# A change to a kernel

A Trainium2 kernel in Tile. Each change is traced through the code before it is run; then its result is given, and at the end why.

## The inputs

From the reference program:

~~~python
kernel_name = 'mk_gnn_preln_d1_gnn_r8_0cdbfd'
_drawn_inputs = setup_inputs
def setup_inputs(seed: int=0):
    np.random.seed(seed)
    _w = jnp.asarray
    def _rec_inputs():
        import jax
        import jax.numpy as jnp
        _gk = jax.random.key(seed)
        x = -0.0008691 + 1 * jax.random.normal(jax.random.fold_in(_gk, 1), (6250, 128), jnp.float32)
        _s = jax.random.randint(jax.random.fold_in(_gk, 2), (100000,), 0, 6250, jnp.int32)
        _d = jax.random.randint(jax.random.fold_in(_gk, 3), (100000,), 0, 6250, jnp.int32)
        _loop = jnp.arange(6250, dtype=jnp.int32)
        src = jnp.concatenate([_s, _d, _loop])
        dst = jnp.concatenate([_d, _s, _loop])
        _o = jnp.argsort(dst, stable=True)
        src = src[_o]
        dst = dst[_o]
        return (x, src, dst)
    x, src, dst = _rec_inputs()
    def _L0_gnn_setup():
        import jax, jax.numpy as jnp
        import numpy as np
        N_NODES = 1250
        N_EDGES = 80000
        IN_CH = 128
        OUT_CH = 128
        key = jax.random.key(seed)
        k1, k2, k3, k4 = jax.random.split(key, 4)
        x = jax.random.normal(k1, (N_NODES, IN_CH), dtype=jnp.float32)
        edge_index = jax.random.randint(k2, (2, N_EDGES), 0, N_NODES, dtype=jnp.int64)
        bound = 1.0 / np.sqrt(2 * IN_CH)
        W = jax.random.uniform(k3, (OUT_CH, 2 * IN_CH), dtype=jnp.float32, minval=-bound, maxval=bound)
        b = jax.random.uniform(k4, (OUT_CH,), dtype=jnp.float32, minval=-bound, maxval=bound)
        return {'x': x, 'W': W, 'b': b, 'edge_index': edge_index}
    _L0_gnn_all = _L0_gnn_setup()
    _L0_gnn_in = {k: v for k, v in _L0_gnn_all.items() if k in ('W', 'b')}
    del _L0_gnn_all
    return {'x': x, 'src': src, 'dst': dst, 'L0_gnn_W': _L0_gnn_in['W'], 'L0_gnn_b': _L0_gnn_in['b']}
def setup_inputs(seed=0):
    import zlib
    import numpy as np
    out = dict(_drawn_inputs(seed))
    spreads = {}
    factors = {}
    for name, (base, spread) in spreads.items():
        noise = np.random.default_rng([zlib.crc32(name.encode()), seed]).standard_normal(out[name].shape)
        drawn = base * np.exp(spread * noise) if base else spread * noise
        out[name] = jnp.asarray(drawn.astype(out[name].dtype))
    for name, factor in factors.items():
        out[name] = (out[name] * factor).astype(out[name].dtype)
    return out
~~~

## The kernel

This version passes the check below. Parts that the changes do not touch are left out, as marked.

~~~python
import math
from contextlib import ExitStack
import concourse.bass as bass
import concourse.tile as tile
from concourse import mybir
from concourse.masks import make_identity
F32 = mybir.dt.float32
F32R = mybir.dt.float32r
F16 = mybir.dt.float16
BF16 = mybir.dt.bfloat16
I32 = mybir.dt.int32
I16 = mybir.dt.int16
AF = mybir.ActivationFunctionType
ALU = mybir.AluOpType
PSUM = bass.MemoryType.PSUM
DRAM = bass.MemoryType.DRAM
P = 128
FMAX = float.fromhex("0x1.fffffep+127")
FMAXR = float.fromhex("0x1.ffep+127")
VMAX = 1.0e30
WMAX = 1.0e30
EPS = 1e-5
MAGIC = 12582912.0
L = 125
LD = 49
WIN = 1792
NBLK = WIN // P
HWIN = 1024
SH = 41
# ... lines 30 to 36 stand in the diff
LEAD = 20
AHEAD = 36
# ... lines 39 to 45 stand in the diff
DB = PB + 13
H = NBLK // 2
def divisor_near(n, target, most):
    return min((d for d in range(1, most + 1) if n % d == 0), key=lambda d: abs(d - target))
def gnn_kernel(tc, x, src, dst, W, b, out):
    nc = tc.nc
    N, C = x.shape
    E = src.shape[0]
    Q = N // L
    assert C == P and Q * L == N and Q <= 50 and P * LD >= N and E >= 2 * HWIN and N < 1 << DB - PB
    KROW = 50
    GQ = 10
    NG = GR // U
    assert GR % U == 0 and GR + OV <= ST and NS <= ST and 2 * WIN <= 1 << PB
    STEP = round(E * LD / N)
    LASTD = N - (P - 1) * LD
    PARTS = ((0, 112), (112, L))
    deg = E / N
    near = [min(max(round((P * i + P / 2) / deg - WN / 2), 0), LD - WN) for i in range(NBLK)]
    DPARTS = ((0, 4, 126), (4, 8, 162), (8, 12, 196), (12, 16, 234), (16, 20, 268), (20, 24, 298), (24, 28, 320), (28, 32, 350),
              (32, LD, GR + 1))
    LATED = DPARTS[-1][0]
    SG = Q - MG
    V = nc.vector
    G_ = nc.gpsimd
    A_ = nc.scalar
    T_ = nc.tensor
    S_ = nc.sync
    NPAD = P * LD
    LN_ = P // TL * TL
    NT_LAST = P - LN_
    NL = N - LN_ * LD
    RB = 2 * LD
    def at(ap, offset, pattern):
        return bass.AP(tensor=ap.tensor, offset=ap.offset + offset, ap=pattern)
    def gather(o, table, idx, behind=None):
        i = G_.indirect_dma_start(out=o, out_offset=None, in_=table,
                                  in_offset=bass.IndirectOffsetOnAxis(ap=idx, axis=0))
        if behind is not None:
            tc.add_manual_dep(i.ins, behind.ins.name,
                              mybir.DependencyInfo(mybir.DependencyClass.Sync, mybir.DependencyReason.DATA))
    def iota(o, pattern, base, mult):
        G_.iota(o, pattern=pattern, base=base, channel_multiplier=mult, allow_small_or_imprecise_dtypes=True)
    with ExitStack() as ctx:
        const = ctx.enter_context(tc.tile_pool(name="const", bufs=1))
        dram = ctx.enter_context(tc.tile_pool(name="dram", bufs=1, space=DRAM))
        Bt = dram.tile([NPAD, C], F32, name="Bt")
        LE = dram.tile([NT_LAST * LD, 1], I32, name="LE")
        SC = dram.tile([2, 1], I32, name="SC")
        LT = dram.tile([P * ST, 1], I32, name="LT")
        M = dram.tile([P * (GR + 2), C], F32, name="M")
        M_v = M.rearrange("(k p) c -> p k c", p=P)
        bad = const.tile([1, 1], I32, name="bad")
        ident = const.tile([P, P], F32, name="ident")
        wT = const.tile([P, 2 * C], F32, name="wT")
        bb = const.tile([L, C], F32, name="bb")
        eps = const.tile([L, 1], F32, name="eps")
        with ExitStack() as body:
            body.enter_context(tc.manual_schedule())
            keep = body.enter_context(tc.tile_pool(name="keep", bufs=1))
            identb = keep.tile([P, P], BF16, name="identb")
            Bp = keep.tile([L + 1, 2, Q, C], F32R, name="Bp")
            Sel = keep.tile([P, Q, L + 1], F16, name="Sel")
            acc = keep.tile([P, Q * (L + 1)], F32, name="acc")
            X = keep.tile([P, Q * C], F32, name="X")
            IQ = keep.tile([P, Q], BF16, name="IQ")
            IW = keep.tile([P, WN, 2], BF16, name="IW")
            IL = keep.tile([P, NBLK, LD], BF16, name="IL")
            nlo = keep.tile([P, NBLK], F32, name="nlo")
            T3 = keep.tile([P, 4, WIN], BF16, name="T3")
            TD, TV = (T3[:, i].rearrange("p (r t) -> p r t", t=2) for i in range(2))
            TQ = T3[:, 2:].rearrange("p i r -> p (i r)").rearrange("p (r t) -> p r t", t=2)
            Vb = [keep.tile([P, 512], F16, name=f"Vb{i}") for i in range(2)]
            Vf = [keep.tile([P, 512], F16, name=f"Vf{i}") for i in range(2)]
            zero = keep.tile([P, 2 * C], BF16, name="zero")
            ridx = keep.tile([P, GR], I32, name="ridx")
            slim = keep.tile([P, GR], F32, name="slim")
            lane_dl = keep.tile([P, NS], I32, name="lane_dl")
            badc = keep.tile([P, 32], F32, name="badc")
            ones = keep.tile([P, P], F32, name="ones")
# ... lines 126 to 151 left out
            def gather_row(behind=None):
                k = state["gathered"]
                if k < GR:
# ... lines 155 to 177 left out
            for u_ in (1, 0):
                homes[u_] = []
                for w_ in (SQ, WN):
                    n_ = units[u_][1] * w_ * NBLK
                    h_ = early_b[:, at_:at_ + n_]
                    homes[u_].append(h_.rearrange("p (r w) -> p r w", w=w_) if w_ == SQ else
# ... lines 184 to 187 left out
            def pieces(u_):
                l0, nl = units[u_]
                OHQ, OHD = homes[u_]
# ... lines 191 to 214 left out
            def mats(u_, a, z):
                l0, nl = units[u_]
                t, off = divmod(l0, TL)
                n = cols[t]
                if off == 0 and a == 0:
                    if t > 0:
                        pvs[t] = loop["ps_v"].tile([P, 512], F32, name="pv")
                OHQ, OHD = homes[u_]
                pv = pvs[t][:, :n].rearrange("q (l d) -> q l d", d=LD)
                for j in range(a, min(z, nl // 2 * NBLK)):
                    l, i = j // NBLK * 2, j % NBLK
                    r = (l // 2 * NBLK + i) * 2
                    w = OHQ[:, r:r + 2].rearrange("p s q -> p (s q)")
                    r = (l // 2 * H + i // 2) * 2
                    m = OHD[:, r:r + 2, :, i % 2]
                    if l0 + l + 2 < P:
                        todo = ((pv[:, off + l:off + l + 2, near[i]:near[i] + WN], m),)
                    else:
                        todo = ((pv[:, off + l, near[i]:near[i] + WN], m[:, 0]),
                                (pv[:, off + l + 1], loop["OHL"][:, i]))
                    for o, m in todo:
                        T_.matmul(o, w, m, start=off + j == 0, stop=True, skip_group_check=True)
            def square(t):
# ... lines 238 to 241 left out
                for j in range(2):
                    src_ = pv[SQ * j:SQ * j + Q, :, j]
                    k0, k1 = SQ * j, SQ * j + Q
                    ops.append((v[:Q, :, j], src_, AF.Identity, shift_u[k0:k1]))
                    ops.append((v[SQ:SQ + Q, :, j], src_, AF.Square, shift_f[k0:k1]))
                ops.append((Vf[t % 2][:Q, :n], Vb[t % 2][:Q, :n], AF.Identity, shift_v[:Q, 1:]))
                ops.append((Vf[t % 2][SQ:SQ + Q, :n], Vb[t % 2][:Q, :n], AF.Square, shift_v[:Q, :1]))
# ... lines 249 to 254 left out
            with ExitStack() as pre:
# ... lines 256 to 316 left out
                for a, z, o in ((0, MG, -SG), (MG, SG, MG), (SG, Q, 0)):
# ... lines 318 to 421 left out
                for r in range(2):
                    S_.dma_start(Bp[L:L + 1, r, :SG].bitcast(F32), at(frow, r * C, [list(frow.ap[0]), [0, SG], [1, C]]))
                    S_.dma_start(Bp[L:L + 1, r, SG:].bitcast(F32), at(frow, C, [list(frow.ap[0]), [0, MG], [1, C]]))
                S_.dma_start(M_v[:, 0], none)
                for j, w_ in enumerate((swin, dwin)):
# ... lines 427 to 463 left out
                def apart():
                    V.tensor_copy(bs[:, :P], spread.pop("p")[:1, :P])
# ... lines 466 to 475 left out
                NP_ = Q // 2
                steps = [dict() for _ in range(NP_)]
# ... lines 478 to 512 left out
                def remainder(k):
                    pm = steps[k].pop("pm")
# ... lines 515 to 524 left out
                for k in range(NP_ + 2):
                    for f, n in ((turn, k), (product, k - 1), (first_b, k - 1), (remainder, k - 2), (staged, k - 1)):
                        if 0 <= n < NP_:
                            micro.append((n if f is turn else -1, lambda f=f, n=n: f(n),
                                          {turn: 0.25, product: 1.02, remainder: 0.13}.get(f, 0.0)))
                def ln(n):
                    for _ in range(min(n, len(micro))):
# ... lines 532 to 534 left out
                        micro.pop(0)[1]()
# ... lines 536 to 570 left out
                def count(w, e=None, first=False, last=False):
# ... lines 572 to 578 left out
                    queue.append(mm)
                    return e
                def flush(keep_):
                    while len(queue) > keep_:
                        queue.pop(0)()
# ... lines 584 to 606 left out
                V.tensor_scalar(count(negb, first=True), qn, 2.0 * MG, None, op0=ALU.is_lt)
# ... lines 608 to 624 left out
                for g, i in ((1, -1), (2, 4), (3, 9), (4, 14)):
                    q0, qh, q1 = g * GQ, g * GQ + GQ // 2, g * GQ + GQ
                    if g > 1:
                        among[i].append(lambda a=q0, z=qh: moments(a, z))
                    among[i + 1].append(lambda a=qh, z=q1: moments(a, z))
                    among[i + 2].append(lambda g=g, a=q0, z=q1: later.__setitem__(g, scales(a, z)))
                    among[i + 4].append(lambda g=g: settled(g))
# ... lines 632 to 640 left out
                for j in range(Q // GQ):
# ... lines 642 to 644 left out
                    among[(0, 1, 4, 8, 12)[j]].append(put_x)
                for i in range(10):
                    among[24 + i].append(lambda i=i: sels(i))
                for i, lag in enumerate(lags):
# ... lines 649 to 691 left out
                def spread_a():
                    p = spread.pop("n")
                    V.tensor_scalar_add(rows[:, 0, :P], p[:1, :P], -float(GR))
# ... lines 695 to 698 left out
                    V.scalar_tensor_tensor(rows[:, 3, :P], lrow, float(GR - OV - ST), rows[:, 3, :P], op0=ALU.add, op1=ALU.add)
                    V.tensor_scalar_max(rows[:, 3, :P], rows[:, 3, :P], 0.0)
                    V.tensor_scalar(badc[:1, 3:4], rows[:, 1, P + 1:P + 2], 0.0, None, op0=ALU.is_gt)
                def spread_c():
                    p = spread["c"] = ps_m.tile([P, 512], F32, name="pm")
                    for j, (r, o) in enumerate(((3, 0), (1, 1), (1, 2))):
                        T_.matmul(p[:, j:j + 1], rows[:, r, o:o + P], ones[:1, :1], start=True, stop=True)
                def spread_b():
                    p = spread.pop("c")
                    V.tensor_copy(cols_, p[:, :1])
                    V.tensor_copy(over_, p[:, 1:2])
                    V.tensor_scalar(lim, over_, -1.0, float(GR), op0=ALU.mult, op1=ALU.add)
# ... lines 711 to 723 left out
                def turned(t, h, *todo):
                    pt = dup.rearrange("p (j l) -> p j l", l=P)
                    a, z = ((0, 8), (8, NBLK))[h]
                    for j in range(a, z):
                        if t is TD:
                            T_.matmul(pt[:, j], one_b[:1], near_b[:1, j:j + 1].to_broadcast([1, P]), start=True, stop=False)
                        for m, (e, w) in enumerate(todo):
# ... lines 731 to 755 left out
                def build(u_):
                    for f in pieces(u_):
                        paced(f())
                    mats(u_, 0, UL * NBLK)
# ... lines 760 to 764 left out
                def clear(o):
                    A_.copy(o[:, :, Q:], zero[:, :SQ - Q].rearrange("p (o n) -> p o n", o=1).to_broadcast([P, o.shape[1], SQ - Q]))
                def clear_early(u_):
                    clear(homes[u_][0])
# ... lines 769 to 773 left out
                rest = {i: [] for i in range(12)}
                both = [(t, h, todo) for t, todo in ((TD, ((dlc, identb),)), (TV, ((vm, identb), (low, negL))),
                                                     (TQ, ((dups, sgI), (name, halfI)))) for h in (0, 1)]
                turns = [lambda t=t, h=h, todo=todo: turned(t, h, *todo) for t, h, todo in both]
                rest[0] += [spread_0, spread_a, lambda: rest_of(3, lambda: kept(1024), lambda: kept(1536), turns[0]), spread_c]
                rest[1] += [spread_b, lambda: rest_of(3, *turns[1:4]), lambda: rest_of(-(-len(micro) // 5), *turns[4:])]
                rest[5] += [load_first]
                rest[6] += [lambda: clear_early(0), lambda: own_last(0), lambda: own_last(1), lambda: own_last(2),
                            lambda: own_last(3), lambda: clear_early(1)]
                rest[7] += [begin_rows, lambda: build(0), lambda: A_.activation(scrap, less, AF.Copy, accum_out=badc[:, 0:1])]
                rest[8] += [lambda: build(1), first_own] + [lambda j=j: feats(0, j) for j in range(6)]
                for i in range(11):
                    step = pass_(i)
                    if i > 7:
                        paced(step)
                    for f in rest[i]:
                        f()
                tail_ = mask[:, :NS]
                V.tensor_scalar(tail_, kk, nres, float(63 << DB), op0=ALU.is_gt, op1=ALU.mult)
                V.tensor_tensor(pk[:, :NS], pk[:, :NS], tail_, ALU.bitwise_or)
                S_.dma_start(LT.rearrange("(p s) o -> p (s o)", p=P), pk[:, :ST])
                assert state["gathered"] < LEAD
                while state["gathered"] < LEAD:
                    gather_row()
                first, part, moved, sd = (X.bitcast(I32)[:, GB * U * C + j * OV:GB * U * C + (j + 1) * OV + (j == 3)]
                                          for j in range(4))
                V.tensor_copy(part, pk[:, GR - OV:GR])
                V.tensor_scalar(ridx[:, R0:GR - OV], pk[:, R0:GR - OV], PB, (1 << DB - PB) - 1, op0=ALU.logical_shift_right,
                                op1=ALU.bitwise_and)
                V.tensor_scalar(lane_dl, pk[:, :NS], DB, None, op0=ALU.logical_shift_right)
                gather(first, LT[:, :], cols_[:, 0:1])
                V.tensor_scalar(moved, kk[:, :OV], ovm, None, op0=ALU.is_gt)
                def limits(s, dl):
                    n_ = s.shape[-1]
                    V.tensor_tensor(s, dl[:, 1:n_ + 1], dl[:, :n_], ALU.is_equal)
                    V.tensor_scalar(s, s, -0.5, FMAX, op0=ALU.add, op1=ALU.mult)
                limits(slim[:, 1:GR - OV], lane_dl)
                V.tensor_copy(sd[:, :1], lane_dl[:, GR - OV - 1:GR - OV])
                dl_b = dlc.rearrange("p (b s) -> p b s", s=P)
                V.tensor_copy(edge[:, 0], dl_b[:, :, 0])
                V.tensor_scalar(edge[:, 1], dl_b[:, :, P - 1], float(LD), 1.0 - WN, op0=ALU.min, op1=ALU.add)
                S_.dma_start(bb, at(b, 0, [[0, L], [1, C]]))
            with ExitStack() as main:
                Rp = main.enter_context(tc.tile_pool(name="Rp", bufs=1))
                R = Rp.tile([P, LD, C], F32, name="R")
                mid = ExitStack()
                hot = mid.enter_context(tc.tile_pool(name="hot", bufs=1))
                ohp = mid.enter_context(tc.tile_pool(name="ohp", bufs=6))
                two = mid.enter_context(tc.tile_pool(name="two", bufs=2))
                ps_z = mid.enter_context(tc.tile_pool(name="ps_z", bufs=3, space=PSUM))
                ps_s = mid.enter_context(tc.tile_pool(name="ps_s", bufs=2, space=PSUM))
                ps_v = mid.enter_context(tc.tile_pool(name="ps_v", bufs=1, space=PSUM))
                OHQs = [hot.tile([P, m * NBLK, SQ], BF16, name=f"OHQ{m}") for m in (UL, TL - UL)]
                OHDs = [hot.tile([P, m * H, WN, 2], BF16, name=f"OHD{m}") for m in (UL, TL - UL)]
                loop["OHL"] = hot.tile([P, NBLK, LD], BF16, name="OHL")
                loop["ps_v"] = ps_v
                for u_ in range(2, len(units)):
                    homes[u_] = (OHQs[u_ % 2], OHDs[u_ % 2])
                own_b = {}
                def load_own(t):
                    c0 = tiles[t][0] * LD
                    nb = cols[t] // 98
                    own_b[t] = two.tile([98, 5, C], F32, name="ownb", bufs=1)
                    S_.dma_start(own_b[t][:, :nb], Bt[c0:c0 + cols[t]].rearrange("(k r) c -> r k c", r=98))
                def put_own(t):
                    c0 = tiles[t][0] * LD
                    z = ps_z.tile([P, 512], F32, name="z")
                    for k in range(cols[t] // 98):
                        T_.transpose(z[:, k * 98:k * 98 + 98], own_b[t][:, k], ident[:98, :98])
                    A_.copy(acc[:, c0:c0 + cols[t]], z[:, :cols[t]])
                spare_x = X[:, GB * U * C + 4 * OV + 2:]
                plan = {}
                between = []
                fill = {"most": 6}
                tm = {"pe": 0.0, "dve": 0.0, "act": 0.0, "pool": 0.0}
                land = [0.0] * LEAD
                def spend(e, t, after=0.0):
                    tm[e] = max(tm[e], after) + t
                    return tm[e]
                def at_pair(p, i, f, pe=0.0, act=0.0, dve=0.0):
# ... lines 854 to 861 stand in the diff
                    if p % 2 == 0:
                        for u_, i, due_ in ((p + 3, 0, 9), (p + 4, 10, 23)):
                            if u_ < len(units):
                                costs = (0.62, 0.62, 0.59, 0.59, 0.68, 0.68) if units[u_][1] == UL else (0.43, 0.43, 0.41, 0.41, 0.48, 0.48)
                                at_pair(p, i, lambda u_=u_, costs=costs: (between.extend(zip(pieces(u_), costs)), fill.update(most=6)))
                                for j in range(due_ - 5, due_ + 1):
                                    at_pair(p, j, lambda n=due_ - j: fill.update(most=n))
                for t in range(NT - 1):
                    at_pair(2 * t, 1, lambda t=t: load_own(t + 1))
                    at_pair(2 * t + 1, 4, lambda t=t: put_own(t + 1), pe=0.42, act=0.57)
                def moments_known():
                    for v, op, o in ((VMAX, ALU.is_lt, badc[:L, 16:17]), (-VMAX, ALU.is_gt, badc[:L, 17:18])):
                        V.tensor_scalar(fl[:L, :Q], mv[:, :, 1], v, None, op0=op, op1=ALU.add, accum_out=o)
                        V.tensor_scalar(o, o, -1.0, float(Q), op0=ALU.mult, op1=ALU.add)
                def lists_known():
                    V.tensor_scalar(badc[:, 2:3], nres, float(NS), None, op0=ALU.is_gt)
                    V.tensor_scalar(badc[:, 4:5], over_, float(OV), None, op0=ALU.is_gt)
                    V.tensor_tensor(own_n[:, :2], own_n[:, :2], own_n[:, 2:], ALU.add)
                    V.tensor_tensor(own_n[:, :1], own_n[:, :1], own_n[:, 1:2], ALU.add)
                    V.tensor_tensor(badc[:, 6:7], own_n[:, :1], cnt_x, ALU.not_equal)
                def edges_known():
                    V.tensor_tensor(fl[:, :NBLK], edge[:, 0], nlo, ALU.is_lt)
                    V.tensor_tensor(fl[:, NBLK:2 * NBLK], edge[:, 1], nlo, ALU.is_gt)
                    V.tensor_reduce(badc[:, 7:8], fl[:, :2 * NBLK], axis=mybir.AxisListType.X, op=ALU.add)
                    V.tensor_tensor(badc[:, 7:8], badc[:, 7:8], body_m, ALU.mult)
                def handed():
                    V.copy_predicated(part, moved, first)
                    V.tensor_scalar(ridx[:, GR - OV:], part, PB, (1 << DB - PB) - 1, op0=ALU.logical_shift_right,
                                    op1=ALU.bitwise_and)
                    V.tensor_scalar(sd[:, 1:], part, DB, None, op0=ALU.logical_shift_right)
                    V.scalar_tensor_tensor(sd[:, 1:], moved, 64.0, sd[:, 1:], op0=ALU.mult, op1=ALU.add)
                    limits(slim[:, GR - OV:], sd)
                at_pair(0, 2, moments_known, dve=0.8)
# ... lines 895 to 907 stand in the diff
                def one_hots(t, i):
                    n = cols[t]
                    both = []
                    for j in range(2):
                        both.append([])
                        for f, q in slots[i // 2][j]:
                            z = ps_z.tile([P, 512], F32, name="z")
                            oh = ohp.tile([L + 1, TL * LD], F32R, name="oh")
                            T_.matmul(z[:L + 1, :n], Sel[:, order[i // 2][j]], f[t % 2][:, :n], start=True, stop=True)
                            A_.activation(oh[:, :n], z[:L + 1, :n], AF.Relu)
                            tm["oh"] = spend("act", 0.475, spend("pe", n * 0.43e-3))
# ... lines 919 to 924 stand in the diff
                acc2 = None
                to_get = [(d, k1) for d0, d1, k1 in DPARTS[:-1] for d in range(d0, d1)]
                acc_v = acc[:, :P * LD].rearrange("c (p d) -> c d p", d=LD)
                FS = (0, 4, 8, 12, 16, 20, 24, 28, 32, 36, 40, 43, 46, LD)
                done = [len(pairs) - j for j in (24, 22, 21, 19, 18, 16, 15, 13, 12, 10, 8, 6, 4)]
                wait, early = 2, 30
                span_ = len(pairs) - early
                own_pe = []
                for k, (t, i) in enumerate(pairs):
                    n = sum(len(x) for x in slots[i // 2])
                    own_pe.append((n * 0.43e-3 + 2 * n * 0.457e-3) * cols[t] + sum(x[1] for x in plan.get((t, i // 2), ())))
                own_pe.append(0.0)
                def get_rows(limit):
                    n = 0
                    while state["ends"] and to_get and n < limit and state["ran"] >= min(to_get[0][1] + U, GR):
                        d, k1 = to_get.pop(0)
                        gather(R[:, d], M[:(k1 + 1) * P, :], last_e[:, d:d + 1])
                        spend("pool", 1.26)
                        n += 1
                def one_row():
                    step = stream_step()
                    spend("dve", 0.265)
                    for _ in range(1 + (state["ran"] % 8 == 0)):
                        if state["gathered"] < min(state["ran"] + AHEAD, (state["ran"] // U + GB) * U, GR):
                            gather_row(step)
                            land.append(spend("pool", 1.26, tm["dve"]) + 2.0)
                    if state["ran"] % 3 == 0:
                        get_rows(1)
                def one_piece():
                    f, c = between.pop(0)
                    f()
                    spend("dve", c)
                def fill_in(k):
                    due = GR * (k + 1 - wait) / (span_ - wait)
                    until = tm["pe"] + own_pe[k + 1]
                    def row():
                        n = state["ran"]
                        if n >= GR or not (n < due - 3 or n < due + 8 and n < state["gathered"] and land[n] <= tm["dve"]):
                            return False
                        one_row()
                        return True
                    apart = not row()
                    while between and (apart or len(between) > fill["most"] or state["ran"] < due - 1 or tm["dve"] + 0.4 < until):
                        one_piece()
                        apart = False
                        if state["ran"] < due + 2 or tm["dve"] + 0.2 < until:
                            if not row():
                                break
                    while state["ran"] < min(due - 4, GR):
                        one_row()
                def more_rows(to):
                    while state["ran"] < min(to, GR):
                        one_row()
                def find_ends():
                    e1 = ends
                    w = spare_x[:, NS // 2:NS // 2 + 4 * LD].rearrange("p (j d) -> p j d", d=LD)
                    V.tensor_scalar(ends, ends, -0.5, 0.5 * NS, op0=ALU.mult, op1=ALU.add)
                    for j, (d0, d1, k1) in enumerate(DPARTS[:-1]):
                        V.tensor_scalar(badc[:, 24 + j:25 + j], e1[:, d1:d1 + 1], float(k1), None, op0=ALU.is_gt)
                    V.tensor_tensor(badc[:, 11:12], e1[:, LATED:LATED + 1], lim, ALU.is_gt)
                    has, late, cross, idx = (w[:, j] for j in range(4))
                    lo, hi = e1[:, :LD], e1[:, 1:]
                    V.tensor_tensor(has, hi, lo, ALU.is_gt)
                    V.tensor_scalar(late, hi, lim, None, op0=ALU.is_gt)
                    V.scalar_tensor_tensor(cross, lo, lim, late, op0=ALU.is_lt, op1=ALU.mult)
                    V.scalar_tensor_tensor(idx, late, jump, hi, op0=ALU.mult, op1=ALU.add)
                    V.tensor_tensor(hi, idx, cross, ALU.mult)
                    V.tensor_reduce(over_, hi, axis=mybir.AxisListType.X, op=ALU.add)
                    for j, v in enumerate((lim, over_)):
                        V.tensor_scalar(mend_i[:, j:j + 1], v, float(P), lane, op0=ALU.mult, op1=ALU.add)
                    V.tensor_scalar(hi, idx, -1.0, GR + 1.0, op0=ALU.mult, op1=ALU.add)
                    V.tensor_tensor(hi, hi, cross, ALU.mult)
                    V.tensor_tensor(idx, idx, hi, ALU.add)
                    V.scalar_tensor_tensor(idx, idx, float(P), has, op0=ALU.mult, op1=ALU.mult)
                    V.tensor_scalar(last_e, idx, lane, None, op0=ALU.add)
                    S_.dma_start(LE.rearrange("(p d) o -> p (d o)", p=NT_LAST), last_e[LN_:])
                    S_.dma_start(nat, LE.rearrange("(b r) o -> r (b o)", r=RB))
                    state["ends"] = True
                def finish(g):
                    d0, d1 = FS[g], FS[g + 1]
                    m = d1 - d0
                    p = ps_v.tile([P, 512], F32, name="pv")
                    for j in range(m):
                        T_.transpose(p[:LN_, j * C:(j + 1) * C], acc_v[:, d0 + j, :LN_], ident)
                    r = R[:LN_, d0:d1]
                    V.tensor_tensor(r, r, p[:LN_, :m * C].rearrange("p (d c) -> p d c", c=C), ALU.max)
                    if g % 2 or d1 == LD:
                        d0 = FS[g - g % 2]
                        G_.dma_start(out=at(out, d0 * C, [[LD * C, LN_], [1, (d1 - d0) * C]]), in_=R[:LN_, d0:d1], accum_op=ALU.add)
                def judge():
                    z = ps_z.tile([P, 512], F32, name="z")
                    T_.matmul(z[:1, :32], ones[:, :1], badc, start=True, stop=True)
# ... lines 1017 to 1023 stand in the diff
                    n = cols[t]
                    c0 = tiles[t][0] * LD
                    if i == 0:
                        acc2 = two.tile([P, 2, TL * LD], F32, name="acc2", bufs=1)
                    oh_at = oh_next
                    nxt = one_hots(*pairs[k + 1]) if k + 1 < len(pairs) else None
                    for f, pe_, act_, dve_ in plan.get((t, i // 2), ()):
                        f()
                        spend("act", act_, spend("pe", pe_) if pe_ else 0.0)
                        spend("dve", dve_)
                    ps = ps_s.tile([P, 2, 512], F32, name="ps")
                    for j in range(2):
                        todo = [(Bp[:, e, q], o) for o, q in oh[j] for e in range(2)]
                        for m, (w, o) in enumerate(todo):
                            T_.matmul(ps[:, j, :n], w, o[:, :n], start=m == 0, stop=m == len(todo) - 1)
                    oh_next = tm["oh"]
                    spend("pe", sum(len(x) for x in oh) * 2 * n * 0.457e-3, max(oh_at, tt_at[0]))
                    tt_at = (tt_at[1], spend("dve", n * 2 / 0.96e3 + 0.07, tm["pe"]))
                    a = acc2[:, :, :n]
                    if i == 0:
                        o = acc[:, c0:c0 + n].rearrange("c (o n) -> c o n", o=1).to_broadcast([P, 2, n])
                        V.tensor_tensor(a, ps[:, :, :n], o, ALU.max)
                    else:
                        V.tensor_tensor(a, a, ps[:, :, :n], ALU.max)
                    fill_in(k)
                    if k == len(pairs) - early:
                        more_rows(GR)
                        get_rows(LATED)
                        for j, t_ in enumerate((mend, none)):
                            gather(t_, M[:(GR + 1) * P, :], mend_i[:, j:j + 1])
                    if k == len(pairs) - early + 5:
                        V.tensor_tensor(mend, mend, none, ALU.max)
                        S_.dma_start(M_v[:, GR + 1], mend)
                        for d in range(LATED, LD):
                            gather(R[:, d], M[:, :], last_e[:, d:d + 1])
                    if k == len(pairs) - early + 16:
                        nb = NT_LAST // 2
                        R2 = two.tile([RB, 5, C], F32, name="ownb", bufs=1)[:, :nb]
                        xn = X[:RB, :nb * C].rearrange("p (b c) -> p b c", c=C)
                        for j in range(nb):
                            gather(R2[:, j], M[:, :], nat[:, j:j + 1])
                        for b0, b1, r1 in ((0, nb - 1, RB), (nb - 1, nb, NL - (nb - 1) * RB)):
                            S_.dma_start(xn[:r1, b0:b1], at(out, (LN_ * LD + b0 * RB) * C, [[C, r1], [RB * C, b1 - b0], [1, C]]))
                    if k in done:
                        finish(done.index(k))
                        spend("dve", 0.6, spend("pe", 0.5))
                    oh = nxt
                    if i == Q - 2:
                        spend("dve", 0.57)
                        V.tensor_tensor(acc[:, c0:c0 + n], acc2[:, 0, :n], acc2[:, 1, :n], ALU.max)
                    if k in ends_at:
                        c = ends_at.index(k)
                        dump = spare_x[:, :NS // 2].bitcast(BF16)
                        A_.activation(dump, lane_dl, AF.Sign, scale=2.0, bias=nbias[:, c:c + 1],
                                      accum_out=ends[:, c:c + 1])
                        spend("act", 0.8)
                    if k == ends_at[-1] + 2:
                        find_ends()
                        spend("dve", 4.5)
                    if k == ends_at[-1] + 6:
                        judge()
                p = ps_z.tile([P, 512], F32, name="z")
                nb = NT_LAST // 2
                for j in range(nb):
                    T_.transpose(p[:RB, j * C:(j + 1) * C], acc[:, LN_ * LD + j * RB:LN_ * LD + j * RB + RB], ident)
                V.tensor_tensor(R2, R2, p[:RB, :nb * C].rearrange("p (b c) -> p b c", c=C), ALU.max)
                V.tensor_tensor(R2, R2, xn, ALU.add)
                for e, b0, b1, r1 in ((S_, 0, nb // 2, RB), (A_, nb // 2, nb - 1, RB), (A_, nb - 1, nb, NL - (nb - 1) * RB)):
                    e.dma_start(at(out, (LN_ * LD + b0 * RB) * C, [[C, r1], [RB * C, b1 - b0], [1, C]]), R2[:r1, b0:b1])
                mid.close()
        EB = divisor_near(E, P, P)
        beyond = nc.values_load(bad[0:1, 0:1], min_val=0, max_val=1 << 24)
        with tc.If(beyond > 0):
            with tc.tile_pool(name="any", bufs=1) as pool, tc.tile_pool(name="any2", bufs=2) as work, \
                    tc.tile_pool(name="ps_a", bufs=2, space=PSUM) as ps_a:
                BT = pool.tile([P, N], F32, name="BT")
                best = pool.tile([P, N], F32, name="best")
                V.memset(best, -FMAX)
                for n in range(Q):
                    t = work.tile([L, C], F32, name="t")
# ... lines 1104 to 1145 left out
def kernel(**inputs):
# ... lines 1147 to 1151 left out
    for name in _INS:
        a = np.ascontiguousarray(inputs[name])
        arrays[f"in_{name}"] = a
        args.append(nc.dram_tensor(f"in_{name}", a.shape, mybir.dt.from_np(a.dtype), kind="ExternalInput").ap())
    args.append(nc.dram_tensor("out_x", inputs["x"].shape, F32, kind="ExternalOutput").ap())
# ... lines 1157 to 1160 left out
~~~

## The check

Each version is built for the chip and then run in the instruction-level simulator with its race detector on. The run must end, and the outputs must be finite and agree with the reference within bounds. A version can fail by a data race, a semaphore race, a deadlock, NaN or inf, wrong values, a read of memory that it has not written, or a refusal by the build. The simulator fills memory that was never written with NaN and refuses most reads of bytes that still belong to an earlier tile. Tile gives a tile its slot at its first write; tiles of one tag take their slots in the order in which the code first writes them, while other ready work may be reordered; a deadlock over slots is found when the kernel is built.

## Change 1, to the kernel above

~~~diff
--- before.py
+++ after.py
@@ -30,7 +30,7 @@
 NS = 472
 ST = 576
 OV = 136
-GR = 390
+GR = 384
 R0 = 32
 U = 6
 GB = 7
@@ -39,7 +39,7 @@
 TL = 10
 UL = 6
 MID = 62
-MG = 5
+MG = 6
 SQ = 64
 WN = 14
 PB = 12
@@ -854,8 +854,8 @@
                     plan.setdefault((p // 2, i + 12 * (p % 2)), []).append((f, pe, act, dve))
                 for p in range(2 * NT):
                     if p + 2 < len(units):
-                        for j, i in enumerate((0, 2, 3, 5) if p % 2 else (2, 4, 5, 7, 9, 10)):
-                            at_pair(p, i, lambda u_=p + 2, j=j: mats(u_, 7 * j, 7 * j + 7), pe=0.39)
+                        for j, i in enumerate((0, 1, 2, 4) if p % 2 else (0, 2, 4, 6, 8, 10)):
+                            at_pair(p, i, lambda u_=p + 2, j=j: mats(u_, 7 * j, 7 * j + 7), pe=0.2)
                         if p % 2:
                             for j in range(6):
                                 at_pair(p, 6 + j, lambda t=(p + 2) // 2, j=j: feats(t, j), act=0.46 if j < 4 else 0.7)
@@ -895,13 +895,12 @@
                 at_pair(0, 4, lists_known, dve=0.8)
                 at_pair(0, 6, edges_known, dve=0.6)
                 at_pair(1, 4, handed, dve=1.4)
-                at_pair(0, 1, lambda: clear(OHQs[0]), act=1.2)
                 at_pair(0, 3, lambda: clear(OHQs[1]), act=0.9)
                 twos = [*range(MG), *range(SG, Q)]
                 ones_ = list(range(MG, SG))
                 order = []
                 for k in range(Q // 2):
-                    order.append([twos.pop(0) if k % 5 in (1, 3) and twos else ones_.pop(0), ones_.pop(0)])
+                    order.append([twos.pop(0) if k % 2 and twos else ones_.pop(0), ones_.pop(0)])
                 assert not twos and not ones_
                 slots = [[((Vf, SG + x % SG), (Vb, SG - 1 - x % SG)) if x < MG or x >= SG else ((Vb, SG - 1 - x),) for x in o] for o in order]
                 pairs = [(t, i) for t in range(NT) for i in range(0, Q, 2)]
@@ -919,6 +918,7 @@
                             both[-1].append((oh, q))
                     return both
                 oh = one_hots(*pairs[0])
+                clear(OHQs[0])
                 for f in pieces(2):
                     f()
                 spend("dve", 4.0)
@@ -1017,7 +1017,7 @@
                     bsum = two.tile([1, 1], F32, name="bsum", bufs=1)
                     V.tensor_reduce(bsum, z[:1, :32], axis=mybir.AxisListType.X, op=ALU.add)
                     V.tensor_copy(bad, bsum)
-                ends_at = [k for k in range(4, len(pairs)) if k % NP_ in (0, 2, 4, 5, 7, 9, 10, 12, 14, 15, 24)][:LD + 1]
+                ends_at = [k for k in range(4, len(pairs)) if k % NP_ in (0, 2, 4, 6, 8, 10, 12, 14, 15, 17, 24)][:LD + 1]
                 tt_at = (0.0, 0.0)
                 oh_next = tm["oh"]
                 for k, (t, i) in enumerate(pairs):
~~~

### Trace

1. The diff, hunk by hunk.
   - `GR` 390→384: sizes of `ridx`, `slim`, `M`; `NG`; the streamed row count; the `GR - OV` split.
   - `MG` 5→6: `SG` 45→44; split of the 50 blocks; `twos`, `slots`, fills of `Bp` row `L`.
   - `mats` placement: even p at i = 0,2,4,6,8,10; odd p at 0,1,2,4; the cost `pe` becomes 0.2. Touches `OHQs`, `OHDs`, the one-slot `ps_v` bank.
   - `clear(OHQs[0])` leaves the plan at (0,1); `order` takes a two on odd k.
   - `clear(OHQs[0])` goes after `one_hots(*pairs[0])`, before `pieces(2)`.
   - `ends_at` residues change; touches `ends`, `nbias`, and through `dump` the `spare_x` bytes.

2. `GR`. `GR % U` is 384 % 6 = 0, so `NG` is 64. `GR + OV` = 520 <= `ST` = 576. `M` has 386 row groups; the highest static write printed is `M_v[:, GR + 1]` = 385, inside. Early row gathers use `M[:(k1 + 1) * P]` with k1 at most 350, below 384. `DPARTS` ends with `GR + 1`, which follows. The tiles sized by `GR` only shrink.

3. Are the upper `ridx` columns read before `handed` writes them? The body writes `ridx[:, R0:GR - OV]`, that is 32..247; `handed` writes 248..383 at `at_pair(1, 4, ...)`, pair 16. The `fill_in` target there is 384·(17−2)/(295−2) ≈ 20 rows, and gathering runs at most `AHEAD` = 36 beyond the rows run, near 60. That is far below 248. `slim` splits at the same column. Rows 0..31 come from left-out lines, independent of `GR`.

4. Does the row stream end? `more_rows(GR)` at k = 325−30 = 295 runs until `ran` = 384. Each `one_row` gathers while `gathered < min(ran + 36, (ran // 6 + 7) * 6, 384)`, starting from 20 ahead, so gathering stays ahead and stops at 384. `get_rows` uses `min(k1 + U, GR)`; the largest need is 356. The stream's own store code is left out.

5. `MG` in the ordering. `twos` is 0..5 and 44..49, 12 entries; `ones_` is 6..43, 38 entries. Over k = 0..24 odd k occurs 12 times: 12 twos popped; ones popped are 13·2 + 12 = 38. `assert not twos and not ones_` holds.

6. `slots` by hand. x = 0: `(Vf, 44)`, `(Vb, 43)`; x = 5: `(Vf, 49)`, `(Vb, 38)`; x = 44: 44 and 43 again; x = 49: 49 and 38. Ones: x = 6 gives `Vb`, 37; x = 43 gives 0. All of 0..49 is covered within Q, twos occupying 38..49, exactly `2 * MG` = 12 blocks, agreeing with `tensor_scalar(..., qn, 2.0 * MG, None, op0=ALU.is_lt)`. The row-`L` loads split at `SG` with counts 44 and 6, summing to 50. The three-part fill `((0, MG, -SG), (MG, SG, MG), (SG, Q, 0))` is also written in the names. Its body and the count code are left out.

7. Could the residual lists outgrow the shorter `GR`? More two-blocks leave fewer residual edges. The mean in-degree of 33 over 50 blocks is λ = 0.66; excess over one is 0.177 per block. `OV` = 136 is there for the excess. Should a limit be exceeded, the `badc` checks send the run into `tc.If(beyond > 0)`.

8. `ohp` has 6 slots. With lookahead, two consecutive pairs hold at most 3 + 2 = 5 `oh` tiles; at the tile boundary k%25 = 24 then 0 gives 2 + 2. No slot shortage. In `one_hots`, `ps_z` tiles are read at once by the `Relu` that follows each.

9. `mats` coverage. Even units have 6 lanes: 3·14 = 42 products in six calls of 7. Odd units have 4: 28, in four calls. The last unit has 2 lanes: 14 values of `j` with two products each, cut by `min(z, nl // 2 * NBLK)`. No product is dropped.

10. Is unit 2 ready at pair 0, now that the first `mats` sits at i = 0? `pieces(2)` runs fully before the loop. `w = OHQ[:, r:r + 2]...` reads all 64 columns, the padding Q..63 included. The old clear at pair 1 would now come too late, leaving NaN; but the moved `clear(OHQs[0])` writes `o[:, :, Q:]` before the loop. `zero` lies in `keep`, open throughout `body`. `A_.copy` on SBUF is legal. That read is covered.

11. Is unit p + 4 ready at i = 0 of the next even p? Its six pieces enter at i = 10, and `fill["most"]` goes 5,4,3,2,1,0 over i = 18..23. The loop in `fill_in` may break, but only after one piece whenever `len(between)` exceeds `most`, so one per pair suffices: the list is empty after i = 23. The `mats` comes two pairs later, at the next i = 0. Odd units are due at 9 and first used at 12. `OHQs[1]` is cleared at pair 3, before pair 12.

12. Are the operands overwritten too early? Pieces of p + 4 enter at i = 10, where the last `mats` of p + 2 is earlier in the plan list; pieces run later in `fill_in`. Odd units' last `mats` is at 16, before their next pieces at the following i = 0. The order of writing gives Tile the dependencies.

13. The `pv` bank. New `pv` is first written at i = 0; the old tile's last readers are `feats` at i = 18..21 of the previous tile. The last `mats` is at 16, before `feats` at 18. `finish` first uses the tag at k = 301, after the last `feats` at 11·25 + 23 = 298. `start=off + j == 0` still falls on the first product of the bank only, the order the Trainium skill's PSUM page asks for in an accumulation group. No cycle over the single slot.

14. `ends_at`. Tile 0 from k = 4 gives 9 entries (4,6,8,10,12,14,15,17,24), tiles 1–3 give 33, tile 4 gives 8, to k = 114: 50 columns = `LD + 1`. `find_ends` runs at 116 and `judge` at 120, after `edges_known`, `lists_known` and `moments_known` in tile 0. `dump` lies in `spare_x`, whose base is unaltered.

15. Forecast. Nothing printed breaks; the riskiest access, the pair-0 read of padding in `OHQs[0]`, is closed by `clear(OHQs[0])` standing before the loop. The remaining doubt is left-out code that might assume `MG` = 5 or an odd `NG`. A pass is expected.

Verdict before the run: it passes the check (chance of passing: 83 in 100).

### Result

The version passed the check. It also gave the right result on a Trainium2 chip.

## Why change 1 passed

A near version read memory that it had not written, or went out of bounds:

~~~text
RuntimeError: Attempt to read data for sbuf tensor OHQ6_1529 (id: 105) accessed memory that's potentially conflicting with
  - dwin_240 (line 370, 
~~~

From that version to this one:

~~~diff
--- before.py
+++ after.py
@@ -896,5 +896,4 @@
                 at_pair(0, 6, edges_known, dve=0.6)
                 at_pair(1, 4, handed, dve=1.4)
-                at_pair(0, 1, lambda: clear(OHQs[0]), act=1.2)
                 at_pair(0, 3, lambda: clear(OHQs[1]), act=0.9)
                 twos = [*range(MG), *range(SG, Q)]
@@ -920,4 +919,5 @@
                     return both
                 oh = one_hots(*pairs[0])
+                clear(OHQs[0])
                 for f in pieces(2):
                     f()
~~~

The tightest place is the first product of unit 2. The change starts the even-p `mats` calls at index 0 instead of 2, so that call runs in pair 0. Its weights `OHQ[:, r:r + 2].rearrange("p s q -> p (s q)")` take all 64 columns per slot, including padding columns 50 to 63. The printed write to them is `A_.copy(o[:, :, Q:], ...)` in `clear`.

In the kernel before the change, `at_pair(0, 1, lambda: clear(OHQs[0]), act=1.2)` preceded the first `mats` at index 2. The near version kept that clear at index 1 while `mats` already ran at index 0. Its message refuses a read of `OHQ6` (`OHQs[0]`, `UL` = 6) over bytes of `dwin`. The printed message does not name the reader. The repair moves only the clear of columns 50 to 63, and the only printed read of those columns is that matmul.

The deciding rule is the check's: it refuses most reads of bytes that still belong to an earlier tile. Here `clear(OHQs[0])` stands before `pieces(2)` and the loop, so the padding is written first and Tile orders the read after the write. The other half, `OHQs[1]`, is cleared in pair 3 and first read in pair 12.

On the chip the near version is not run. The stale columns feed output rows 50 to 63 of each half, while the printed reads in `square` take `pv[SQ * j:SQ * j + Q, :, j]`.

The trace in hindsight. The forecast was right. Step 10 decided it: it found the 64-column read, the old clear in pair 1 and the moved clear before the loop.

Step 10 is false in one phrase, "leaving NaN": the near run was refused because the bytes still belonged to `dwin`.

The recounts hold: 38 ones in step 5, six and four calls in step 9, k = 301 against 298 in step 13, and 50 entries ending at k = 114 in step 14.

Steps 4, 6 and 15 left doubt on unprinted stream, fill and count code; the pass settles that it works with `MG` = 6 and `NG` = 64 on the tested inputs. Step 7 rests on a Poisson estimate.

To carry over. When a planned matmul moves to an earlier index, check every column its operand reads, padding included, and confirm that the one-time clear of that padding is written earlier in the code than the new first read.
